# Wider PSUM bank rotation for the first and last tiles, earlier stores of the split Q and K parts, and a reordered start of the feed-forward matmuls

A Trainium2 kernel in raw Bass, reviewed for correctness before it was run.

## The reference

~~~python
import numpy as np
import jax
import jax.numpy as jnp
def _softmax(x, axis=-1):
    return jax.nn.softmax(x, axis=axis)
def _gelu(x):
    return jax.nn.gelu(x, approximate=True)
def _silu(x):
    return jax.nn.silu(x)
def _sigmoid(x):
    return jax.nn.sigmoid(x)
def _layernorm(x, axis=-1, eps=1e-05):
    m = jnp.mean(x, axis=axis, keepdims=True)
    v = jnp.var(x, axis=axis, keepdims=True)
    return (x - m) / jnp.sqrt(v + eps)
def _scatter_add(tgt, idx, src, axis=0):
    return tgt.at[idx].add(src)
def _segment_sum(src, seg, n):
    return jax.ops.segment_sum(src, seg, n)
kernel_name = 'mk_flamingo_gated_d1_seqx_r8_a0ae12'
def setup_inputs(seed: int=0):
    np.random.seed(seed)
    _w = jnp.asarray
    def _rec_inputs():
        import jax
        import jax.numpy as jnp
        _rk = jax.random.key(seed)
        x = -0.0002928 + 1 * jax.random.normal(jax.random.fold_in(_rk, 1), (16, 64, 256), jnp.float32)
        _lenS = 64 - jax.random.randint(jax.random.fold_in(_rk, 7), (16,), 0, max(1, 64 // 4) + 1, jnp.int32)
        _lenS2 = 64 - jax.random.randint(jax.random.fold_in(_rk, 8), (16,), 0, max(1, 64 // 4) + 1, jnp.int32)
        _ctx_2048P = jax.random.normal(jax.random.fold_in(_rk, 11), (16, 16, 256), jnp.float32)
        _ctx_2048c = jax.random.dirichlet(jax.random.fold_in(_rk, 511), 0.3 * jnp.ones((16,), jnp.float32), (16, 64))
        _ctx_2048t = jnp.einsum('bsk,bkd->bsd', _ctx_2048c, _ctx_2048P)
        _ctx_2048t = _ctx_2048t * jax.lax.rsqrt(jnp.mean(jnp.square(_ctx_2048t)) + 1e-12) * 0.953939
        ctx_2048 = -1.39393e-06 + 0.999914 * (_ctx_2048t + 0.3 * jax.random.normal(jax.random.fold_in(_rk, 611), (16, 64, 256), jnp.float32))
        _g = jax.random.normal(jax.random.fold_in(_rk, 9001), (2, 1), jnp.float32)
        _g = jnp.sign(_g) * jnp.maximum(jnp.abs(_g), 1.0) + (_g == 0) * 1.0
        g_xattn = _g[0]
        g_ffn = _g[1]
        return (x, ctx_2048, g_xattn, g_ffn)
    x, ctx_2048, g_xattn, g_ffn = _rec_inputs()
    def _L0_xattn_setup():
        import jax, jax.numpy as jnp
        import numpy as np
        N_HEADS = 8
        ROPE_BASE = 10000.0
        def _rope(x, d):
            t = x.shape[2]
            theta = 1.0 / ROPE_BASE ** (jnp.arange(0, d, 2, dtype=jnp.float32) / d)
            idx = jnp.arange(t, dtype=jnp.float32)[:, None] * theta[None, :]
            idx2 = jnp.concatenate([idx, idx], axis=-1)
            cos = jnp.cos(idx2)[None, None, :, :]
            sin = jnp.sin(idx2)[None, None, :, :]
            x_rope, x_pass = (x[..., :d], x[..., d:])
            d2 = d // 2
            neg_half = jnp.concatenate([-x_rope[..., d2:], x_rope[..., :d2]], axis=-1)
            x_rope = x_rope * cos + neg_half * sin
            return jnp.concatenate([x_rope, x_pass], axis=-1)
        def _proj(W, b, x):
            return jnp.einsum('oc,bct->bot', W, x) + b[None, :, None]
        key = jax.random.key(seed)
        ks = jax.random.split(key, 12)
        B, CH, T = (4, 64, 256)
        s = 1.0 / np.sqrt(CH)
        return {'x': jax.random.normal(ks[0], (B, CH, T), jnp.float32), 'c': jax.random.normal(ks[1], (B, CH, T), jnp.float32), 'Wq': jax.random.normal(ks[2], (CH, CH), jnp.float32) * s, 'bq': jax.random.normal(ks[3], (CH,), jnp.float32) * 0.01, 'Wk': jax.random.normal(ks[4], (CH, CH), jnp.float32) * s, 'bk': jax.random.normal(ks[5], (CH,), jnp.float32) * 0.01, 'Wv': jax.random.normal(ks[6], (CH, CH), jnp.float32) * s, 'bv': jax.random.normal(ks[7], (CH,), jnp.float32) * 0.01, 'Wo': jax.random.normal(ks[8], (CH, CH), jnp.float32) * s, 'bo': jax.random.normal(ks[9], (CH,), jnp.float32) * 0.01}
    _L0_xattn_all = _L0_xattn_setup()
    _L0_xattn_in = {k: v for k, v in _L0_xattn_all.items() if k in ('Wq', 'bq', 'Wk', 'bk', 'Wv', 'bv', 'Wo', 'bo')}
    del _L0_xattn_all
    def _L0_ffn_setup():
        import jax, jax.numpy as jnp
        import numpy as np
        BF16 = jnp.bfloat16
        E4M3 = jnp.float8_e4m3fn
        FEATURES = 256
        HIDDEN = 1024
        B, S = (4, 256)
        def _qdot(x, w, out_dtype=BF16):
            return jnp.dot(x.astype(E4M3), w.astype(E4M3), preferred_element_type=out_dtype)
        key = jax.random.key(seed)
        k1, k2, k3 = jax.random.split(key, 3)
        x = jax.random.normal(k1, (B, S, FEATURES), dtype=BF16)
        w_gating = jax.random.normal(k2, (2, FEATURES, HIDDEN), dtype=jnp.float32) / np.sqrt(FEATURES)
        w_linear = jax.random.normal(k3, (HIDDEN, FEATURES), dtype=jnp.float32) / np.sqrt(HIDDEN)
        return {'x': x, 'w_gating': w_gating, 'w_linear': w_linear}
    _L0_ffn_all = _L0_ffn_setup()
    _L0_ffn_in = {k: v for k, v in _L0_ffn_all.items() if k in ('w_gating', 'w_linear')}
    del _L0_ffn_all
    return {'x': x, 'ctx_2048': ctx_2048, 'g_xattn': g_xattn, 'g_ffn': g_ffn, 'L0_xattn_Wq': _L0_xattn_in['Wq'], 'L0_xattn_bq': _L0_xattn_in['bq'], 'L0_xattn_Wk': _L0_xattn_in['Wk'], 'L0_xattn_bk': _L0_xattn_in['bk'], 'L0_xattn_Wv': _L0_xattn_in['Wv'], 'L0_xattn_bv': _L0_xattn_in['bv'], 'L0_xattn_Wo': _L0_xattn_in['Wo'], 'L0_xattn_bo': _L0_xattn_in['bo'], 'L0_ffn_w_gating': _L0_ffn_in['w_gating'], 'L0_ffn_w_linear': _L0_ffn_in['w_linear']}
def reference(x, ctx_2048, g_xattn, g_ffn, L0_xattn_Wq, L0_xattn_bq, L0_xattn_Wk, L0_xattn_bk, L0_xattn_Wv, L0_xattn_bv, L0_xattn_Wo, L0_xattn_bo, L0_ffn_w_gating, L0_ffn_w_linear):
    import jax
    import jax.numpy as jnp
    def _L0_xattn_ref(x, c, Wq, bq, Wk, bk, Wv, bv, Wo, bo):
        import jax, jax.numpy as jnp
        import numpy as np
        N_HEADS = 8
        ROPE_BASE = 10000.0
        def _rope(x, d):
            t = x.shape[2]
            theta = 1.0 / ROPE_BASE ** (jnp.arange(0, d, 2, dtype=jnp.float32) / d)
            idx = jnp.arange(t, dtype=jnp.float32)[:, None] * theta[None, :]
            idx2 = jnp.concatenate([idx, idx], axis=-1)
            cos = jnp.cos(idx2)[None, None, :, :]
            sin = jnp.sin(idx2)[None, None, :, :]
            x_rope, x_pass = (x[..., :d], x[..., d:])
            d2 = d // 2
            neg_half = jnp.concatenate([-x_rope[..., d2:], x_rope[..., :d2]], axis=-1)
            x_rope = x_rope * cos + neg_half * sin
            return jnp.concatenate([x_rope, x_pass], axis=-1)
        def _proj(W, b, x):
            return jnp.einsum('oc,bct->bot', W, x) + b[None, :, None]
        b, ch, t_t = x.shape
        t_s = c.shape[2]
        h = N_HEADS
        kc = ch // h
        d_rope = int(kc * 0.5)
        q = _proj(Wq, bq, x)
        k = _proj(Wk, bk, c)
        v = _proj(Wv, bv, c)
        q = q.reshape(b, h, kc, t_t).transpose(0, 1, 3, 2)
        k = k.reshape(b, h, kc, t_s).transpose(0, 1, 3, 2)
        v = v.reshape(b, h, kc, t_s).transpose(0, 1, 3, 2)
        q = _rope(q, d_rope)
        k = _rope(k, d_rope)
        scores = jnp.einsum('bhqd,bhkd->bhqk', q, k) / jnp.sqrt(jnp.float32(kc))
        p_attn = jax.nn.softmax(scores, axis=-1)
        out = jnp.einsum('bhqk,bhkd->bhqd', p_attn, v)
        out = out.transpose(0, 1, 3, 2).reshape(b, ch, t_t)
        return _proj(Wo, bo, out)
    def _L0_ffn_ref(x, w_gating, w_linear):
        import jax, jax.numpy as jnp
        import numpy as np
        BF16 = jnp.bfloat16
        E4M3 = jnp.float8_e4m3fn
        FEATURES = 256
        HIDDEN = 1024
        B, S = (4, 256)
        def _qdot(x, w, out_dtype=BF16):
            return jnp.dot(x.astype(E4M3), w.astype(E4M3), preferred_element_type=out_dtype)
        ff_gate = _qdot(x, w_gating[0])
        gate_value = jax.nn.gelu(ff_gate)
        ff1 = _qdot(x, w_gating[1])
        activations = gate_value * ff1
        outputs = _qdot(activations, w_linear)
        return outputs
    x = x + jnp.tanh(g_xattn[0]) * _L0_xattn_ref(_layernorm(x, axis=-1), ctx_2048, L0_xattn_Wq, L0_xattn_bq, L0_xattn_Wk, L0_xattn_bk, L0_xattn_Wv, L0_xattn_bv, L0_xattn_Wo, L0_xattn_bo)
    x = x + jnp.tanh(g_ffn[0]) * _L0_ffn_ref(_layernorm(x, axis=-1), L0_ffn_w_gating, L0_ffn_w_linear)
    return x
_drawn_inputs = setup_inputs
def setup_inputs(seed=0):
    import zlib
    import numpy as np
    out = dict(_drawn_inputs(seed))
    spreads = {}
    factors = {'L0_xattn_bq': 14.107, 'L0_xattn_bk': 20.8, 'L0_xattn_bv': 8.0, 'L0_xattn_bo': 8.0}
    for name, (base, spread) in spreads.items():
        noise = np.random.default_rng([zlib.crc32(name.encode()), seed]).standard_normal(out[name].shape)
        drawn = base * np.exp(spread * noise) if base else spread * noise
        out[name] = jnp.asarray(drawn.astype(out[name].dtype))
    for name, factor in factors.items():
        out[name] = (out[name] * factor).astype(out[name].dtype)
    return out
~~~

## The kernel before

This version passed the check below.

Parts that the change does not touch are left out, as marked.

~~~python
from contextlib import ExitStack
import numpy as np
import concourse.bass as bass
from concourse import mybir
ALU = mybir.AluOpType
ACT = mybir.ActivationFunctionType
AX = mybir.AxisListType
F32 = mybir.dt.float32
BF16 = mybir.dt.bfloat16
I32 = mybir.dt.int32
I16 = mybir.dt.int16
B, CH, T = 16, 64, 256
H, D = 8, 8
HID = 1024
P = 128
TILES = B // 2
UNITS = 2 * H
KC = T // P
EPS = 1e-5
SCORE_SCALE = 1.0 / float(np.sqrt(np.float32(D)))
Q_TERMS = (0, 0, 0, 1, 1, 2)
K_TERMS = (0, 1, 2, 0, 1, 0)
TERMS = len(Q_TERMS)
MAX_ROW = 64
F_CH = HID // P
DIRECT_AT, OUT_AT, TURN_AT, ROTATED_AT, V_AT = 3, 7, 10, 11, 14
PAIRS = F_CH // 2
ROWS = TILES * P
HALF = ROWS // 2
HEAD_ORDER = (0, 2, 4, 6, 1, 3, 5, 7)
# ... lines 31 to 36 left out
def rope_tables():
# ... lines 38 to 43 left out
    return np.tile(cos, (P // D, 1)), np.tile(sin, (P // D, 1))
# ... lines 45 to 47 left out
def flamingo_layer(nc, x, ctx, g_xattn, g_ffn, w_heads, b_heads, wo_bv, w_gating, w_linear, cos_sin, ident, ones, out):
# ... lines 49 to 51 left out
    parts_dram = nc.dram_tensor("parts_dram", (2, 2, P, TERMS, T), BF16, kind="Internal").ap()
    with ExitStack() as stack:
        def sb(name, shape, dt):
            return stack.enter_context(nc.sbuf_tensor(name, shape, dt))
        def sem(name):
            return stack.enter_context(nc.semaphore(name))
# ... lines 58 to 85 left out
        left1 = sb("left1", [P, 2 * T], F32)
        parts = sb("parts", [P, 3, 2 * T], BF16)
        q_exp = [sb(f"q_exp{p}", [P, UNITS * T], BF16) for p in range(2)]
        k_exp = [sb(f"k_exp{p}", [P, UNITS * T], BF16) for p in range(2)]
        v_ext = [sb(f"v_ext{p}", [P, KC * 2 * H, 32], F32) for p in range(2)]
        max_cols = sb("max_cols", [P, 2, UNITS], F32)
        max_parts = sb("max_parts", [P, 2, 2, UNITS], BF16)
        max_rows = sb("max_rows", [2 * UNITS, 2, P], BF16)
        probs = sb("probs", [P, 8, KC * T], F32)
        o_t = sb("o_t", [P, 2, T], F32)
        inv_sum = sb("inv_sum", [P, 2 * T // 32, 2], F32)
# ... lines 97 to 101 left out
        xn_b = sb("xn_b", [P, TILES * T], BF16)
        xn_t = sb("xn_t", [P, 2, KC, HALF], BF16)
        w_stage = [sb(f"w_stage{n}", [P, 2 * HID], F32) for n in range(3)]
        w_pow = [sb(f"w_pow{n}", [P, 2 * HID], F32) for n in range(3)]
        w_sum = sb("w_sum", [P, 2 * HID], F32)
        w_gate8 = sb("w_gate8", [P, KC * HID], BF16)
        w_up8 = sb("w_up8", [P, KC * HID], BF16)
        w_down8 = sb("w_down8", [P, F_CH * T], BF16)
        gelu_b, up_b = [ctx_sb[:, n * ROWS:(n + 1) * ROWS].bitcast(BF16).rearrange("p (m r) -> p m r", m=2)
                        for n in range(2)]
        act_b = sb("act_b", [P, 2, 2 * HALF], BF16)
        act_pow = sb("act_pow", [P, 2, 2 * HALF], BF16)
        act_sum = sb("act_sum", [P, 2, 2 * HALF], BF16)
        act8 = (q_exp[0], k_exp[0])
        ffn_b = xn_sb[:, 0:TILES * T // 2].bitcast(BF16)
        def bank(name):
            return stack.enter_context(nc.psum_tensor(name, [P, 512], F32))
        exp_ps = [bank(f"exp_ps{n}") for n in range(2)]
        max_ps = [bank(f"max_ps{n}") for n in range(2)]
        pv_ps = [bank(f"pv_ps{n}") for n in range(2)]
        misc_a = bank("misc_a")
        misc_b = bank("misc_b")
        ffn_ps = (max_ps, exp_ps)
        def scores_ps(i, u):
            return (exp_ps + max_ps)[u % 4] if is_step(i, TILES - 1) else exp_ps[u % 2]
        turned_max = [bank[0:2 * UNITS, 0:P // 2].bitcast(BF16) for bank in (misc_b, misc_a)]
        down_banks = (*pv_ps, misc_a, misc_b)
        def turned_rows(bank):
            return bank[:].bitcast(BF16).rearrange("p (c r) -> p c r", c=KC)
        x_early = sem("x_early")
        x_loaded = sem("x_loaded")
        w_loaded = sem("w_loaded")
        consts_loaded = sem("consts_loaded")
        g_loaded = sem("g_loaded")
        ones_loaded = sem("ones_loaded")
        wts_loaded = [sem(f"wts_loaded{n}") for n in range(3)]
        wts_pow = sem("wts_pow")
        wts_sum = sem("wts_sum")
        wts_ready = sem("wts_ready")
        zeroed_v = sem("zeroed_v")
        zeroed_p = sem("zeroed_p")
        gates_ready = sem("gates_ready")
        bias_done = sem("bias_done")
        ln1 = sem("ln1")
        xn_ready = sem("xn_ready")
        ctx_early = sem("ctx_early")
# ... lines 148 to 155 left out
        qk_ready = sem("qk_ready")
        part0_ready = sem("part0_ready")
        left_ready = sem("left_ready")
        part1_ready = sem("part1_ready")
        part2_ready = sem("part2_ready")
        parts_stored = sem("parts_stored")
        expanded = [sem(f"expanded{s}") for s in range(2)]
        max_done = sem("max_done")
        reduced = sem("reduced")
        maxt_done = sem("maxt_done")
        maxpart_ready = sem("maxpart_ready")
# ... lines 167 to 194 left out
        EARLY = 2
        W_DMAS = 5
        CONST_DMAS = 5
        PARTS_STORED = 6 * 16
        EXPANDED = 3 * 16
        NEWTON_STEPS = 3
        LN_STEPS = 6 + 4 * NEWTON_STEPS
# ... lines 202 to 207 left out
        def run_steps(eng, step):
# ... lines 209 to 215 left out
            for k in range(TILES - 3, TILES):
                one(k, k)
        def is_step(k, *steps):
            return isinstance(k, int) and k in steps
        def rsqrt_start(eng, s, count, moments, norm):
            value, half, y, _ = norm
            eng.tensor_scalar(value, moments, EPS, None, ALU.add).then_inc(s, 1)
            eng.tensor_scalar(half, moments, EPS, -0.5, ALU.add, ALU.mult).then_inc(s, 1)
            eng.wait_ge(s, count + 1)
            eng.tensor_scalar(y.bitcast(I32), value.bitcast(I32), 1, None, ALU.logical_shift_right).then_inc(s, 1)
            eng.wait_ge(s, count + 3)
            eng.tensor_scalar(y.bitcast(I32), y.bitcast(I32), -1.0, float(0x5F3759DF), ALU.mult, ALU.add).then_inc(s, 1)
        def rsqrt_newton(eng, s, count, norm):
            _, half, y, work = norm
            eng.wait_ge(s, count)
            if y.shape[1] == 1:
                eng.scalar_tensor_tensor(work, y, y, half, ALU.mult, ALU.mult).then_inc(s, 1)
                eng.wait_ge(s, count + 1)
            else:
                eng.tensor_tensor(work, y, y, ALU.mult).then_inc(s, 1)
                eng.wait_ge(s, count + 1)
                count += 1
                eng.tensor_tensor(work, work, half, ALU.mult).then_inc(s, 1)
                eng.wait_ge(s, count + 1)
            eng.scalar_tensor_tensor(y, work, 1.5, y, ALU.add, ALU.mult).then_inc(s, 1)
        def round_hidden(eng, m, ready):
            eng.wait_ge(sum_ready, m + 1)
            at = m % PAIRS * 2 * HALF
            eng.tensor_tensor(act8[m // PAIRS][:, at:at + 2 * HALF], act_sum[:, m % 2], act_pow[:, m % 2],
                              ALU.subtract).then_inc(ready, 1)
        def store(eng, s, b):
# ... lines 247 to 250 left out
        def _(sp):
            def load_tiles(dst, src, first, last, loaded):
                for s in range(2):
                    sp.dma_start(dst[64 * s:64 * s + 64, first * T:last * T].rearrange("c (i t) -> c i t", t=T),
                                 src[s][:, first:last, :]).then_inc(loaded, 16)
            load_tiles(x_sb, x_tiles, 0, EARLY, x_early)
            load_tiles(ctx_sb, ctx_tiles, 0, EARLY, ctx_early)
            sp.wait_ge(w_loaded, 16 * W_DMAS)
            load_tiles(x_sb, x_tiles, EARLY, TILES, x_loaded)
            load_tiles(ctx_sb, ctx_tiles, EARLY, TILES, ctx_loaded)
            sp.wait_ge(zeroed_v, 2)
            for g in range(4):
                sp.dma_start(w_out[32 * g:32 * g + 16, :], wo_bv[16 * g:16 * g + 16, :]).then_inc(consts_loaded, 16)
            sp.dma_start(ident_f[:], ident).then_inc(consts_loaded, 16)
            def fetch_ctx(i, p):
                wait(sp, v_done, i - 1)
                for s in range(2):
                    src = ctx_tiles[s][:, bass.ds(i, 1), :].rearrange("c i t -> c (i t)")
                    sp.dma_start(ctx_v[p][64 * s:64 * s + 64, :], src).then_inc(ctx_v_loaded[p], 16)
            def max_trip(i, p, s):
                sp.wait_ge(maxrow_ready, 2 * i + s + 1)
                sp.dma_start(q_exp[p][MAX_ROW:MAX_ROW + 2, s * H * T:(s + 1) * H * T],
                             max_rows[:, s]).then_inc(max_loaded[s], 16)
            def send_out(i, p):
                part_sems = (part0_ready, part1_ready, part2_ready)
                for part, (first, count) in enumerate(((0, 3), (3, 2), (5, 1))):
                    sp.wait_ge(part_sems[part], i + 1)
                    src = parts[:, part:part + 1, 0:T].broadcast_to((P, count, T))
                    sp.dma_start(parts_dram[p, 0][:, first:first + count, :], src).then_inc(parts_stored, 16)
                for first, count in ((0, 3), (3, 2), (5, 1)):
                    sp.dma_start(parts_dram[p, 1][:, first:first + count, :],
                                 parts[:, 0:count, T:2 * T]).then_inc(parts_stored, 16)
            def bring_in(i, p, s):
                wait(sp, scores_done, UNITS * (i - 2) + H * (s + 1))
                if is_step(i, 1):
                    sp.wait_ge(max_done, H * s + 1)
                side = slice(s * H * T, (s + 1) * H * T)
                sp.dma_start(q_exp[p][MAX_ROW:MAX_ROW + 2, side], zero_rows[:]).then_inc(expanded[s], 16)
                sp.wait_ge(parts_stored, PARTS_STORED * (i + 1))
                for n, dst in enumerate((q_exp[p], k_exp[p])):
                    src = parts_dram[p, n][64 * s:64 * s + 64].rearrange("(u d) a t -> (d a) u t", d=D)
                    sp.dma_start(dst[0:TERMS * D, side].rearrange("r (u t) -> r u t", t=T),
                                 src).then_inc(expanded[s], 16)
            def step(k, par, project, split, maxima, exps, finish):
                if maxima:
                    bring_in(k + 1, 1 - par, 1)
                if exps:
                    max_trip(k, par, 1)
                if split:
                    if is_step(k, -2):
                        sp.wait_ge(zeroed_v, 3)
                        sp.wait_ge(zeroed_p, 3)
                        for p in range(2):
                            sp.dma_start(k_exp[p][MAX_ROW:MAX_ROW + 2, :].bitcast(F32), ones).then_inc(ones_loaded, 16)
                    fetch_ctx(k + 2, par)
                    send_out(k + 2, par)
                    bring_in(k + 2, par, 0)
                if maxima:
                    max_trip(k + 1, 1 - par, 0)
            run_steps(sp, step)
            for b in range(TILES // 2):
                sp.wait_ge(out_ready, b + 1)
                for s in range(2 if b < 2 else 1):
                    store(sp, s, b)
            sp.wait_ge(out_stored, 16 * TILES)
        @block.gpsimd
        def _(pool):
# ... lines 318 to 321 left out
            def load_weights(n):
                if n < 2:
                    src = w_gating[n].rearrange("(c p) f -> p c f", p=P)
                    stage = w_stage[n][:].rearrange("p (c f) -> p c f", c=KC)
                else:
                    src = w_linear.rearrange("(f p) t -> p f t", p=P)
                    stage = w_stage[n][:].rearrange("p (f t) -> p f t", t=T)
                pool.dma_start(stage, src).then_inc(wts_loaded[n], 16)
            def half_of(t, c):
                return t[:, c * HID:(c + 1) * HID]
# ... lines 332 to 340 left out
            def split_parts(i):
                pool.wait_ge(qk_ready, i + 1)
                pool.wait_ge(part0_ready, i + 1)
                wait(pool, part2_ready, i)
                wait(pool, part1_ready, i)
                nc.gpsimd.tensor_tensor(left1[:], qk[:], parts[:, 0, :], ALU.subtract).then_inc(left_ready, 1)
                pool.wait_ge(left_ready, i + 1)
                pool.wait_ge(part1_ready, i + 1)
                nc.gpsimd.tensor_tensor(parts[:, 2, :], left1[:], parts[:, 1, :],
                                        ALU.subtract).then_inc(part2_ready, 1)
            def of_both(t):
                return t.rearrange("p (n t) -> p n t", n=2)
# ... lines 353 to 358 left out
            def rotate_by_sin(i):
# ... lines 360 to 362 left out
                wait(pool, left_ready, i)
                wait(pool, part0_ready, i)
                pool.wait_ge(cos_done, i + 1)
                pool.wait_ge(sin_done, i + 1)
                nc.gpsimd.tensor_tensor(qk[:], by_cos[:], by_sin[:], ALU.add).then_inc(qk_ready, 1)
            norm2_ap = [n[:] for n in norm2]
            def second_newton(i):
                _, half, y, work = norm2_ap
                for n in range(NEWTON_STEPS):
# ... lines 372 to 374 left out
                    pool.wait_ge(ln2, base + 1)
                    nc.gpsimd.tensor_tensor(work, work, half, ALU.mult).then_inc(ln2, 1)
                    pool.wait_ge(ln2, base + 2)
                    nc.gpsimd.tensor_tensor(work, work, one_and_half[:], ALU.add).then_inc(ln2, 1)
# ... lines 379 to 436 left out
        def _(act):
# ... lines 438 to 444 left out
            for n, g in enumerate((g_xattn, g_ffn)):
                act.dma_start(gates[:, n:n + 1], g.broadcast_to((P, 1))).then_inc(g_loaded, 16)
            act.wait_ge(g_loaded, 32)
            nc.scalar.activation(tanh_g[:], gates[:], ACT.Tanh).then_inc(gates_ready, 1)
# ... lines 449 to 457 left out
            def take_rope(i, direct):
                src, dst = (misc_b, rope_a) if direct else (misc_a, rope_b)
                act.wait_ge(proj_done, 4 * i + (2 if direct else 4))
                wait(act, cos_done if direct else sin_done, i)
                for n in range(2):
                    b = 2 * n + (0 if direct else 1)
                    nc.scalar.activation(dst[:, n * T:(n + 1) * T], src[:, n * T:(n + 1) * T], ACT.Identity,
                                         bias=b_proj[:, b:b + 1]).then_inc(rope_done, 1)
            def take_v(i, p):
# ... lines 467 to 470 left out
                for hl in range(2):
                    nc.scalar.copy(dst[:, :, hl, hl * D:(hl + 1) * D], src[:, :, hl, :]).then_inc(v_ready, 1)
            def take_part0(i):
                act.wait_ge(qk_ready, i + 1)
                wait(act, parts_stored, PARTS_STORED * i)
                wait(act, part2_ready, i)
                nc.scalar.copy(parts[:, 0, :], qk[:]).then_inc(part0_ready, 1)
            def take_part1(i):
                act.wait_ge(left_ready, i + 1)
                nc.scalar.copy(parts[:, 1, :], left1[:]).then_inc(part1_ready, 1)
            def take_y(i):
                act.wait_ge(wo_done, i + 1)
# ... lines 483 to 487 left out
            def take_max(i, s):
                act.wait_ge(maxt_done, 2 * i + s + 1)
                wait(act, max_loaded[s], 16 * i)
                nc.scalar.copy(max_rows[:, s], turned_max[s]).then_inc(maxrow_ready, 1)
            def take_turned(n, bank, first, count):
                act.wait_ge(xt_done, n + 1)
                at = slice(first % 4 * P, (first % 4 + count) * P)
                nc.scalar.copy(xn_t[:, first // 4, :, at], turned_rows(bank)[:, :, at]).then_inc(xt_ready, 1)
            def step(k, par, project, split, maxima, exps, finish):
                for u in range(UNITS):
                    if exps:
                        act.wait_ge(scores_done, UNITS * k + u + 1)
                        wait(act, pv_done, 4 * k + u // 4 - 1)
                        nc.scalar.activation(probs[:, u % 8, :], scores_ps(k, u)[:], ACT.Exp,
                                             scale=SCORE_SCALE).then_inc(exp_done, 1)
                    if u == 0 and exps:
                        take_v(k, par)
# ... lines 505 to 522 left out
            run_steps(act, step)
            def gelu(j, slot, chunk):
                act.wait_ge(up_done, j + 1)
                at = slice(chunk * HALF, (chunk + 1) * HALF)
                nc.scalar.activation(gelu_b[:, slot, at], ffn_ps[chunk][0][:], ACT.Gelu_apprx_tanh).then_inc(
                    gelu_ready, 1)
                nc.scalar.copy(up_b[:, slot, at], ffn_ps[chunk][1][:]).then_inc(gelu_ready, 1)
            def take_down(b):
                act.wait_ge(down_done, b + 1)
                nc.scalar.copy(ffn_b[:, cols(b, 2 * T)], down_banks[b][:]).then_inc(ffnb_ready, 1)
            for m in range(2 * PAIRS):
# ... lines 534 to 551 left out
        def _(dve):
            nc.vector.memset(w_proj[:], 0.0).then_inc(zeroed_v, 1)
            nc.vector.memset(w_out[:], 0.0).then_inc(zeroed_v, 1)
            def first_norm(first, count, base):
                tiles = range(first, first + count)
                for i in tiles:
# ... lines 558 to 590 left out
            def max_high(i, s):
                dve.wait_ge(reduced, UNITS * i + H * (s + 1))
                wait(dve, maxt_done, 2 * (i - 1) + s + 1)
                nc.vector.tensor_scalar(max_parts[:, s, 0, :], max_cols[:, s, :], -1.0, None,
# ... lines 595 to 599 left out
            blocks = o_t[:].rearrange("p s t -> p (s t)").rearrange("p (n r) -> p n r", r=32)
            def divide(i, p, part):
                if part == 0:
                    dve.wait_ge(pv_done, 4 * (i + 1))
# ... lines 604 to 627 left out
            def second_apply(i, steps=LN_STEPS):
                dve.wait_ge(ln2, LN_STEPS * i + steps)
                wait(dve, xnb_ready, i)
                nc.vector.tensor_scalar(xn2[:], x_sb[:, cols(i, T)], moments2[:, 0:1], norm2[2][:], ALU.subtract,
                                        ALU.mult).then_inc(xn2_ready, 1)
            def second_powers(i, part):
                dve.wait_ge(xn2_ready, 3 * i + 1 + part)
                if part == 0:
                    nc.vector.tensor_scalar(xn2_pow[:].bitcast(I32), xn2[:].bitcast(I32), F32_EXPONENT, None,
                                            ALU.bitwise_and).then_inc(xn2_ready, 1)
                else:
                    nc.vector.tensor_scalar(xn2_pow[:], xn2_pow[:], E4M3_MAGIC, E4M3_MAGIC * E4M3_MIN_NORMAL,
                                            ALU.mult, ALU.max).then_inc(xn2_ready, 1)
            def weight_powers(n):
                power = w_pow[n][:]
                dve.wait_ge(wts_loaded[n], 16)
                nc.vector.tensor_scalar(power.bitcast(I32), w_stage[n][:].bitcast(I32), F32_EXPONENT, None,
                                        ALU.bitwise_and).then_inc(wts_pow, 1)
                dve.wait_ge(wts_pow, 2 * n + 1)
                nc.vector.tensor_scalar(power, power, E4M3_MAGIC, E4M3_MAGIC * E4M3_MIN_NORMAL, ALU.mult,
                                        ALU.max).then_inc(wts_pow, 1)
            def step(k, par, project, split, maxima, exps, finish):
                for u in range(UNITS):
                    if maxima:
                        i = k + 1
                        s, h = u // H, u % H
                        dve.wait_ge(max_done, UNITS * i + u + 1)
                        if h == 0:
                            wait(dve, maxpart_ready, 4 * (i - 1) + 2 * s + 2)
                        nc.vector.tensor_reduce(max_cols[:, s, 2 * h:2 * h + 2],
                                                max_ps[u % 2][:].rearrange("p (c t) -> p c t", c=KC),
                                                AX.X, ALU.max).then_inc(reduced, 1)
                    if u == 0 and exps:
                        max_low(k, 1)
                    if u == 0 and is_step(k, TILES - 1):
                        weight_powers(2)
                    if u in (2, 3, 4, 5) and finish:
                        divide(k - 1, 1 - par, u - 2)
                    if u == 8 and maxima:
                        max_high(k + 1, 0)
                    if u == 9 and maxima:
                        max_low(k + 1, 0)
                    if u == 9 and finish:
                        second_stats(k - 1)
                    if u == 10 and finish:
                        second_moments(k - 1)
                    if u == 11 and finish:
                        second_guess(k - 1)
                    if u == 14 and finish:
                        second_apply(k - 1)
                    if u == 15 and finish:
                        second_powers(k - 1, 0)
                    if u == 15 and maxima:
                        max_high(k + 1, 1)
                    if u == 15 and finish:
                        second_powers(k - 1, 1)
                if is_step(k, -2):
                    weight_powers(0)
                    weight_powers(1)
            run_steps(dve, step)
            for part in range(4):
                divide(TILES - 1, 1, part)
            def hidden_sum(m):
                dve.wait_ge(act_ready, 3 * m + 3)
                nc.vector.tensor_tensor(act_sum[:, m % 2], act_b[:, m % 2], act_pow[:, m % 2], ALU.add).then_inc(
                    sum_ready, 1)
            def hidden(m):
                product, power = act_b[:, m % 2], act_pow[:, m % 2]
                dve.wait_ge(gelu_ready, 4 * m + 4)
                nc.vector.tensor_tensor(product, gelu_b[:, m % 2], up_b[:, m % 2], ALU.mult).then_inc(act_ready, 1)
                dve.wait_ge(act_ready, 3 * m + 1)
# ... lines 699 to 727 left out
            output(3)
        @block.tensor
        def _(pe):
            pe.wait_ge(w_loaded, 16 * W_DMAS)
            def project_bias():
                pe.wait_ge(consts_loaded, 16 * CONST_DMAS)
                pe.wait_ge(v_ready, 2)
                for s in range(2):
                    mm = nc.tensor.matmul(misc_b[64 * s:64 * s + 64, 0:1], w_o, bv_sb, start=True, stop=True)
                mm.then_inc(bias_done, 1)
            def project_part(i, direct, of_k):
                dst, n = (misc_b, 0) if direct else (misc_a, 1)
                if of_k:
                    pe.wait_ge(ctx_early if is_step(i, *range(EARLY)) else ctx_loaded, 32)
                    nc.tensor.matmul(dst[:, T:2 * T], w_proj[:, (2 + n) * P:(3 + n) * P], ctx_sb[:, cols(i, T)],
                                     start=True, stop=True).then_inc(proj_done, 1)
                else:
                    pe.wait_ge(xn_ready, i + 1)
                    nc.tensor.matmul(dst[:, 0:T], w_proj[:, n * P:(n + 1) * P], xn_sb[:, cols(i, T)], start=True,
                                     stop=True).then_inc(proj_done, 1)
            def project_v(i, p):
                pe.wait_ge(ctx_v_loaded[p], 16 * (i - p) + 32)
                for c in range(KC):
                    mm = nc.tensor.matmul(misc_b[:, c * P:(c + 1) * P], ctx_v[p][:, c * P:(c + 1) * P],
                                          w_proj[:, 4 * P:5 * P],
                                          start=True, stop=True)
                mm.then_inc(v_done, 1)
            def maximum_scores(i, p, u):
                wait(pe, reduced, UNITS * i + u - 1)
                for c in range(KC):
                    mm = nc.tensor.matmul(max_ps[u % 2][:, c * T:(c + 1) * T],
                                          q_exp[p][:, u * T + c * P:u * T + (c + 1) * P],
                                          k_exp[p][:, u * T:(u + 1) * T], start=True, stop=True)
                mm.then_inc(max_done, 1)
            def scores(i, p, u):
                if is_step(i, TILES - 1) and u >= 2:
                    if u < 4:
                        pe.wait_ge(reduced, UNITS * TILES)
                    else:
                        pe.wait_ge(exp_done, UNITS * i + u - 3)
                else:
                    wait(pe, exp_done, UNITS * i + u - 1)
                at = (u // H * H + HEAD_ORDER[u % H]) * T
                for c in range(KC):
                    mm = nc.tensor.matmul(scores_ps(i, u)[:, c * T:(c + 1) * T],
                                          k_exp[p][:, at + c * P:at + (c + 1) * P],
                                          q_exp[p][:, at:at + T], start=True, stop=True)
                mm.then_inc(scores_done, 1)
            def weigh(i, p, n):
                s, hl = n // 2, n % 2
                pe.wait_ge(exp_done, UNITS * i + 4 * n + 4)
                if n == 0:
                    pe.wait_ge(v_ready, 2 * (i + 1))
                    wait(pe, ot_ready, i - 1)
                for c in range(KC):
                    for g in range(4):
                        mm = nc.tensor.matmul(pv_ps[p][32 * g:32 * g + 32, s * T:(s + 1) * T],
                                              v_ext[p][:, (c * 2 + s) * H + 2 * g + hl, :],
                                              probs[:, (4 * n + g) % 8, c * T:(c + 1) * T],
                                              start=(hl == 0 and c == 0), stop=(hl == 1 and c == KC - 1))
                mm.then_inc(pv_done, 1)
            def turn_maxima(i, s):
                if is_step(i, 0) and s == 0:
                    pe.wait_ge(zeroed_v, 10)
                pe.wait_ge(maxpart_ready, 4 * i + 2 * s + 2)
                nc.tensor.transpose(turned_max[s], max_parts[:, s].rearrange("p j u -> p (j u)"),
                                    ident_b[:]).then_inc(maxt_done, 1)
            def out_projection(i):
                pe.wait_ge(onorm_ready, i + 1)
                for s in range(2):
                    mm = nc.tensor.matmul(misc_a[64 * s:64 * s + 64, 0:T], w_o, o_norm[:, s, :], start=True,
                                          stop=True)
                mm.then_inc(wo_done, 1)
            def turn_rows(bank, first, count):
                pe.wait_ge(xnb_ready, first + count)
                for c in range(KC):
                    for i in range(first, first + count):
                        mm = nc.tensor.transpose(turned_rows(bank)[:, c, i % 4 * P:(i % 4 + 1) * P],
                                                 xn_b[:, i * T + c * P:i * T + (c + 1) * P], ident_b[:])
                mm.then_inc(xt_done, 1)
            def step(k, par, project, split, maxima, exps, finish):
                def capped(i, by):
                    return by * (min(i, TILES - 1) + 1) if isinstance(i, int) else by * (i + 1)
                for u in range(UNITS):
                    if maxima:
# ... lines 813 to 821 left out
                    if u == 1 and finish:
                        weigh(k - 1, 1 - par, 3)
                    if u == 2 and exps:
                        wait(pe, rope_done, capped(k + 2, 4))
                        wait(pe, y_ready, k - 1)
                        turn_maxima(k, 1)
                    if u == 1 and is_step(k, 0):
                        project_bias()
                    if u == DIRECT_AT and project:
                        if is_step(k, 0):
                            pe.wait_ge(gates_ready, 2)
                        wait(pe, rope_done, 4 * (k + 3))
# ... lines 834 to 841 left out
                        if project:
                            pe.wait_ge(rope_done, 4 * (k + 3) + 2)
                        wait(pe, v_ready, 2 * (k + 1))
                        turn_maxima(k + 1, 0)
                    if u == ROTATED_AT and project:
                        wait(pe, rope_done, 4 * (k + 3))
                        wait(pe, maxrow_ready, 2 * (k + 1))
                        wait(pe, y_ready, k)
                        project_part(k + 3, False, False)
                    if u == ROTATED_AT + 1 and project:
                        project_part(k + 3, False, True)
                    if u == V_AT and maxima:
                        wait(pe, maxrow_ready, 2 * (k + 1) + 1)
                        project_v(k + 1, 1 - par)
                    if u == 3 and is_step(k, TILES - 1):
                        pe.wait_ge(v_ready, 2 * TILES)
                        turn_rows(misc_b, 0, 4)
                    if u in (5, 9, 13) and exps:
                        weigh(k, par, (u - 5) // 4)
            run_steps(pe, step)
            def gate_and_up(j, f, half, slot):
                wait(pe, gelu_ready, 2 * (j - 1))
                for w, dst in zip((w_gate8, w_up8), ffn_ps[slot]):
                    for c in range(KC):
                        mm = nc.tensor.matmul(dst[:], w[:, bass.ds(f * P + c * HID, P)], xn_t[:, half, c, :],
                                              start=(c == 0), stop=(c == KC - 1))
                mm.then_inc(up_done, 1)
            def down(at, bank):
                for f in range(F_CH):
                    mm = nc.tensor.matmul(bank[:, 0:T], act8[:, bass.ds(at + f * HALF, P)],
                                          w_down8[:, f * T:(f + 1) * T], start=(f == 0), stop=(f == F_CH - 1))
                mm.then_inc(down_done, 1)
            weigh(TILES - 1, 1, 3)
            def gate_and_up(j, f, half, slot):
                wait(pe, gelu_ready, 2 * (j - 1))
                for w, dst in zip((w_gate8, w_up8), ffn_ps[slot]):
                    for c in range(KC):
                        mm = nc.tensor.matmul(dst[:], w[:, bass.ds(f * P + c * HID, P)], xn_t[:, half, c, :],
                                              start=(c == 0), stop=(c == KC - 1))
                mm.then_inc(up_done, 1)
            def down(m):
                half, first = m // PAIRS, 2 * (m % PAIRS)
                if m < 2 * PAIRS - 1:
                    pe.wait_ge(act8_ready, m + 1)
                else:
                    pe.wait_ge(last_act8_ready, 1)
                for n in range(TILES // 2):
                    for f in (first, first + 1):
                        at = f * HALF + n * P
                        mm = nc.tensor.matmul(down_banks[half * 2 + n // 2][:, n % 2 * T:(n % 2 + 1) * T],
                                              act8[half][:, at:at + P],
                                              w_down8[:, f * T:(f + 1) * T], start=(f == 0 and n % 2 == 0),
                                              stop=(f == F_CH - 1 and n % 2 == 1))
                    if first + 2 == F_CH and n % 2 == 1:
                        mm.then_inc(down_done, 1)
            pe.wait_ge(wts_ready, 4)
            pe.wait_ge(xt_ready, 1)
            for m in range(2 * PAIRS):
                for n in range(2):
                    gate_and_up(2 * m + n, 2 * (m % PAIRS) + n, m // PAIRS, n)
                    if m == 0 and n == 1:
                        pe.wait_ge(maxrow_ready, 2 * TILES)
                        out_projection(TILES - 1)
                if m == 2:
                    pe.wait_ge(wts_ready, 6)
                    pe.wait_ge(ot_ready, TILES)
                if m == PAIRS - 1:
                    pe.wait_ge(y_ready, TILES)
                    turn_rows(misc_a, TILES - 1, 1)
                if m > 2:
                    down(m - 3)
                if m == 1:
                    turn_rows(misc_b, TILES // 2, TILES // 2 - 1)
                if m == PAIRS - 1:
                    pe.wait_ge(xt_ready, 3)
            down(2 * PAIRS - 3)
            down(2 * PAIRS - 2)
            down(2 * PAIRS - 1)
def kernel(x, ctx_2048, g_xattn, g_ffn, L0_xattn_Wq, L0_xattn_bq, L0_xattn_Wk, L0_xattn_bk, L0_xattn_Wv, L0_xattn_bv,
           L0_xattn_Wo, L0_xattn_bo, L0_ffn_w_gating, L0_ffn_w_linear):
    import concourse.bacc as bacc
    from concourse.bass_utils import run_bass_kernel_spmd
    partner = rope_partner()
    cos, sin = rope_tables()
    def column(b):
        return np.asarray(b).reshape(CH, 1)
    def turned(w):
        return np.asarray(w).T
    heads = (L0_xattn_Wq, np.asarray(L0_xattn_Wq)[partner], L0_xattn_Wk, np.asarray(L0_xattn_Wk)[partner], L0_xattn_Wv)
    biases = (L0_xattn_bq, np.asarray(L0_xattn_bq)[partner], L0_xattn_bk, np.asarray(L0_xattn_bk)[partner], L0_xattn_bo)
    ins = {
# ... lines 933 to 937 left out
        "cos_sin": np.stack([cos, sin], axis=1), "ident": np.eye(P, dtype=np.float32),
        "ones": np.full((2, UNITS * T // 2), TWO_BF16_ONES, dtype=np.float32),
    }
    nc = bacc.Bacc("TRN2", target_bir_lowering=False, num_devices=1)
    arrays = {f"in_{name}": np.ascontiguousarray(a) for name, a in ins.items()}
    args = [nc.dram_tensor(name, a.shape, mybir.dt.from_np(a.dtype), kind="ExternalInput").ap()
            for name, a in arrays.items()]
    out = nc.dram_tensor("out", (B, CH, T), F32, kind="ExternalOutput").ap()
# ... lines 946 to 948 left out
~~~

## The change

The change removes stalls at both ends of the attention pipeline. The first tile's maximum scores rotate through all four score banks while the exponential banks are still idle. The last tile's scores take the maximum banks first, so that pair is released first and the first feed-forward matmul can start before the last two exponentials and the last value matmul. Each K part is stored as soon as the part it needs exists, rather than after all three parts, and a shadowed pair of duplicate definitions is removed.

~~~diff
--- before.py
+++ after.py
@@ -122,9 +122,11 @@
         misc_a = bank("misc_a")
         misc_b = bank("misc_b")
         ffn_ps = (max_ps, exp_ps)
         def scores_ps(i, u):
-            return (exp_ps + max_ps)[u % 4] if is_step(i, TILES - 1) else exp_ps[u % 2]
+            return (max_ps + exp_ps)[u % 4] if is_step(i, TILES - 1) else exp_ps[u % 2]
+        def maxima_ps(i, u):
+            return (max_ps + exp_ps)[u % 4] if is_step(i, 0) else max_ps[u % 2]
         turned_max = [bank[0:2 * UNITS, 0:P // 2].bitcast(BF16) for bank in (misc_b, misc_a)]
         down_banks = (*pv_ps, misc_a, misc_b)
         def turned_rows(bank):
             return bank[:].bitcast(BF16).rearrange("p (c r) -> p c r", c=KC)
@@ -271,16 +273,22 @@
                 sp.wait_ge(maxrow_ready, 2 * i + s + 1)
                 sp.dma_start(q_exp[p][MAX_ROW:MAX_ROW + 2, s * H * T:(s + 1) * H * T],
                              max_rows[:, s]).then_inc(max_loaded[s], 16)
             def send_out(i, p):
-                part_sems = (part0_ready, part1_ready, part2_ready)
-                for part, (first, count) in enumerate(((0, 3), (3, 2), (5, 1))):
-                    sp.wait_ge(part_sems[part], i + 1)
-                    src = parts[:, part:part + 1, 0:T].broadcast_to((P, count, T))
-                    sp.dma_start(parts_dram[p, 0][:, first:first + count, :], src).then_inc(parts_stored, 16)
-                for first, count in ((0, 3), (3, 2), (5, 1)):
-                    sp.dma_start(parts_dram[p, 1][:, first:first + count, :],
-                                 parts[:, 0:count, T:2 * T]).then_inc(parts_stored, 16)
+                def store_terms(of_k, first, count, part, part_count):
+                    src = parts[:, part:part + part_count, of_k * T:(of_k + 1) * T]
+                    if part_count < count:
+                        src = src.broadcast_to((P, count, T))
+                    sp.dma_start(parts_dram[p, of_k][:, first:first + count, :], src).then_inc(parts_stored, 16)
+                sp.wait_ge(part0_ready, i + 1)
+                store_terms(0, 0, 3, 0, 1)
+                store_terms(1, 5, 1, 0, 1)
+                sp.wait_ge(part1_ready, i + 1)
+                store_terms(0, 3, 2, 1, 1)
+                store_terms(1, 3, 2, 0, 2)
+                sp.wait_ge(part2_ready, i + 1)
+                store_terms(0, 5, 1, 2, 1)
+                store_terms(1, 0, 3, 0, 3)
             def bring_in(i, p, s):
                 wait(sp, scores_done, UNITS * (i - 2) + H * (s + 1))
                 if is_step(i, 1):
                     sp.wait_ge(max_done, H * s + 1)
@@ -654,9 +662,9 @@
                         dve.wait_ge(max_done, UNITS * i + u + 1)
                         if h == 0:
                             wait(dve, maxpart_ready, 4 * (i - 1) + 2 * s + 2)
                         nc.vector.tensor_reduce(max_cols[:, s, 2 * h:2 * h + 2],
-                                                max_ps[u % 2][:].rearrange("p (c t) -> p c t", c=KC),
+                                                maxima_ps(i, u)[:].rearrange("p (c t) -> p c t", c=KC),
                                                 AX.X, ALU.max).then_inc(reduced, 1)
                     if u == 0 and exps:
                         max_low(k, 1)
                     if u == 0 and is_step(k, TILES - 1):
@@ -752,20 +760,22 @@
                                           w_proj[:, 4 * P:5 * P],
                                           start=True, stop=True)
                 mm.then_inc(v_done, 1)
             def maximum_scores(i, p, u):
-                wait(pe, reduced, UNITS * i + u - 1)
+                wait(pe, reduced, UNITS * i + u - (3 if is_step(i, 0) else 1))
                 for c in range(KC):
-                    mm = nc.tensor.matmul(max_ps[u % 2][:, c * T:(c + 1) * T],
+                    mm = nc.tensor.matmul(maxima_ps(i, u)[:, c * T:(c + 1) * T],
                                           q_exp[p][:, u * T + c * P:u * T + (c + 1) * P],
                                           k_exp[p][:, u * T:(u + 1) * T], start=True, stop=True)
                 mm.then_inc(max_done, 1)
             def scores(i, p, u):
-                if is_step(i, TILES - 1) and u >= 2:
-                    if u < 4:
+                if is_step(i, TILES - 1):
+                    if u < 2:
                         pe.wait_ge(reduced, UNITS * TILES)
                     else:
                         pe.wait_ge(exp_done, UNITS * i + u - 3)
+                elif is_step(i, 0) and u < 2:
+                    pe.wait_ge(reduced, UNITS)
                 else:
                     wait(pe, exp_done, UNITS * i + u - 1)
                 at = (u // H * H + HEAD_ORDER[u % H]) * T
                 for c in range(KC):
@@ -859,25 +869,15 @@
                     if u in (5, 9, 13) and exps:
                         weigh(k, par, (u - 5) // 4)
             run_steps(pe, step)
             def gate_and_up(j, f, half, slot):
-                wait(pe, gelu_ready, 2 * (j - 1))
+                if j < 2:
+                    pe.wait_ge(exp_done, UNITS * TILES - 2 * (1 - j))
+                else:
+                    pe.wait_ge(gelu_ready, 2 * (j - 1))
                 for w, dst in zip((w_gate8, w_up8), ffn_ps[slot]):
                     for c in range(KC):
-                        mm = nc.tensor.matmul(dst[:], w[:, bass.ds(f * P + c * HID, P)], xn_t[:, half, c, :],
-                                              start=(c == 0), stop=(c == KC - 1))
-                mm.then_inc(up_done, 1)
-            def down(at, bank):
-                for f in range(F_CH):
-                    mm = nc.tensor.matmul(bank[:, 0:T], act8[:, bass.ds(at + f * HALF, P)],
-                                          w_down8[:, f * T:(f + 1) * T], start=(f == 0), stop=(f == F_CH - 1))
-                mm.then_inc(down_done, 1)
-            weigh(TILES - 1, 1, 3)
-            def gate_and_up(j, f, half, slot):
-                wait(pe, gelu_ready, 2 * (j - 1))
-                for w, dst in zip((w_gate8, w_up8), ffn_ps[slot]):
-                    for c in range(KC):
-                        mm = nc.tensor.matmul(dst[:], w[:, bass.ds(f * P + c * HID, P)], xn_t[:, half, c, :],
+                        mm = nc.tensor.matmul(dst[:], w[:, c * HID + f * P:c * HID + (f + 1) * P], xn_t[:, half, c, :],
                                               start=(c == 0), stop=(c == KC - 1))
                 mm.then_inc(up_done, 1)
             def down(m):
                 half, first = m // PAIRS, 2 * (m % PAIRS)
@@ -898,8 +898,10 @@
             pe.wait_ge(xt_ready, 1)
             for m in range(2 * PAIRS):
                 for n in range(2):
                     gate_and_up(2 * m + n, 2 * (m % PAIRS) + n, m // PAIRS, n)
+                    if m == 0 and n == 0:
+                        weigh(TILES - 1, 1, 3)
                     if m == 0 and n == 1:
                         pe.wait_ge(maxrow_ready, 2 * TILES)
                         out_projection(TILES - 1)
                 if m == 2:
~~~

## The check

The check is the build for the chip, then a run in the instruction-level simulator with its race detector on. The run must end, and the outputs must be finite and agree with the reference within bounds. The ways it can end:

A. it passes
B. a data race: two accesses to the same memory (SBUF, PSUM or DRAM) that nothing orders, a PSUM bank conflict among them
C. a semaphore race: a wait that different increments can meet, or an increment or clear that is not ordered with a wait and can change what the wait sees
D. deadlock or hang: instructions wait on each other for ever, whether the build finds the cycle, the simulator stops, or the run times out
E. NaN or inf turns up in an output or on the way
F. wrong values: finite, but they differ from the reference by more than the check allows
G. a read of memory that was never written or still holds another tile's data, or an access out of bounds
H. the build refuses the kernel: no space, an operand or instruction that the hardware rules do not allow, or a check of the builder such as low-precision accumulation
I. the chip stops the program with an error

## The review, before the run

**First-tile maxima in four banks.** `maxima_ps(0, u)` is `(max_ps + exp_ps)[u % 4]`, and the PE writer and the DVE reader call the same function. Bank `u % 4` was last read by reduce `u - 4`, which makes `reduced` equal `u - 3`. The new wait asks for exactly that. Units 0 to 3 touch fresh banks.

Tile 1 returns to `max_ps[u % 2]`. Its u=0 waits for `reduced >= 15` and its u=1 for 16. The last tile 0 uses of these banks were units 12 and 13, released at counts 13 and 14.

`scores(0, u)` writes `exp_ps[u]` for u=0 and 1. The last maxima there were units 14 and 15, released at 15 and 16, and `pe.wait_ge(reduced, UNITS)` waits for 16. From u=2 the old `exp_done` wait holds. Tile 0 is reached with integer indices, because the prologue already tests `is_step(k, -2)` and `is_step(k, 0)`.

**Last-tile scores.** Units 0 and 1 use `max_ps` and wait for `reduced >= 128`, which is every reduce. Units 2 and 3 use `exp_ps` and wait for `exp_done >= 111` and 112. Tile 6's units 14 and 15 produce exactly those counts. For u=4 the wait is 113, which is unit 0 of tile 7, the previous user of `max_ps[0]`. ACT reads through the same `scores_ps`.

The wait on 128 now precedes `weigh(TILES - 2, ..., 3)`. DVE's step 6 divides tile 5, whose last weigh was in PE step 6. Its sixteenth reduce therefore needs nothing from PE step 7, and no cycle forms.

**Part stores.** The Q slots are 0–2 from part 0, 3–4 from part 1 and 5 from part 2. The K slots are 5 from part 0, 3–4 from parts 0 and 1, and 0–2 from parts 0 to 2. These match `Q_TERMS` and `K_TERMS`. There are still six DMAs, so `PARTS_STORED = 6 * 16` holds. Every source part is covered by its ready wait.

K rows of `parts_dram[p]` are now overwritten from `part0_ready` on. Q rows already were. The earlier reads, `bring_in(i - 2)`, count in `expanded`, three DMAs per side. PE should have consumed that by unit 8 of the maxima in step i-3, before the rotated projection at `ROTATED_AT` = 11 that feeds `qk_ready` and then part 0. The exact wait line is not shown, but Q depended on the same chain. In `parts`, `take_part0` still waits for all earlier stores, and parts 1 and 2 follow it through `left_ready`.

**Feed-forward start.** `gate_and_up(0)` writes `ffn_ps[0] = max_ps`. The last tile's units 12 and 13 sit there, and the wait is `128 - 2 = 126`, so both exponentials have finished. ACT may still read `exp_ps` for units 14 and 15, which are different banks. The Trainium skill's "PSUM — Partial Sum Buffer" puts collisions at bank by quadrant, so there is no conflict. `gate_and_up(1)` waits for 128. From j=2 the `gelu_ready` wait is unchanged.

The moved `weigh(TILES - 1, 1, 3)` still waits for all 128 exponentials and reads `probs[4:8]`, which nothing rewrites. It accumulates onto `pv_ps[1]`, which the interposed matmuls do not touch. It still precedes `out_projection(TILES - 1)`, which needs the divide that waits for `pv_done`.

GELU may now run before the last weigh. Its outputs alias `ctx_sb`, last read by PE K projections long before `up_done`. `act8` aliases `q_exp[0]` and `k_exp[0]`, while tile 7 uses index 1. The slice that replaces `bass.ds` has the same bounds, and the removed definitions were shadowed.

**Least trusted place.** The `wts_ready >= 4` and `xt_ready >= 1` waits now stand before the last weigh. A producer that needed `pv_done` 32 would deadlock, and part of the pool and ACT code is hidden. What is visible argues against it. The last-tile exponentials need at most `pv_done` 30. The row turn is issued at PE unit 3 of the last step. The powers for weights 0 and 1 are made at step -2. Both waits already preceded the last output projection.

**Numerics.** The matmul operands and the order of accumulation are unchanged.

Chances: A 90%, B 3%, C 1%, D 3%, E 0.5%, F 1%, G 0.5%, H 0.5%, I 0.5%.

Forecast: A.

## The result

The version passed the check.

## Which parts matter

Each of these was run through the same check:

- the change without its part at lines 275 to 282 (from `part_sems = (part0_ready, part1_ready, part2_ready)`) of the kernel before: passed the check
- the change without its part at lines 658 to 758 (from `max_ps[u % 2][:].rearrange("p (c t) -> p c t", c=KC),`) of the kernel before: passed the check
- the change without its part at lines 863 to 902 (from `wait(pe, gelu_ready, 2 * (j - 1))`) of the kernel before: passed the check

## Why

The version passed, and so did three versions that each left out one part of the change. Those three parts therefore do not need one another. The swapped order in `scores_ps` and its new waits in `scores` were not tried alone.

**Maxima of tile 0.** `maxima_ps` gives units 0 to 15 the bank `(max_ps + exp_ps)[u % 4]`, and both the matmul and `tensor_reduce` call it. A bank was last reduced for unit u - 4, which leaves `reduced` at u - 3. The wait `UNITS * i + u - (3 if is_step(i, 0) else 1)` asks for exactly that. Tile 1 returns to two banks and waits for 15 and then 16, while units 12 and 13 released those banks at 13 and 14. With `u - 3` on a later tile, which has only two banks, PE could overwrite a bank before its reduce (not run). Changing only the writer or only the reader would send the reduce to a different bank for half of tile 0's units (not run).

**Handing the banks over.** Units 14 and 15 of tile 0's maxima sit in `exp_ps`. `pe.wait_ge(reduced, UNITS)` holds `scores(0, 0)` and `scores(0, 1)` until both are reduced. Whether a wait in the left-out lines of the PE step would have ordered this anyway is not settled. With the maxima part left out, this wait is stricter than needed, and that version passed.

On tile 7, units 0 and 1 write `max_ps` after `reduced` is 128. Units 2 and 3 write `exp_ps` after `exp_done` is 111 and 112, which tile 6's units 14 and 15 produce. Unit 4 waits for 113, the exponential that read `max_ps[0]`.

The wait for 128 closes no cycle. In DVE step 6, `divide` stands before the sixteenth reduce and waits for `pv_done` 24. PE reaches that count in its own step 6, at `weigh(k - 1, 1 - par, 3)`, before step 7 waits for 128.

**First feed-forward banks.** `gate_and_up(0)` writes `max_ps` after `exp_done` is 126. With the swapped order, tile 7's units 12 and 13 are the last in `max_ps`, and units 14 and 15 are in `exp_ps`, so 126 is enough. The old order put units 14 and 15 in `max_ps`, and there 126 would let PE write a bank that ScalarE still reads (not run). The number and the order belong together. With the feed-forward part left out, the earlier `weigh` waits for 128 before any gate matmul, and that version passed as well.

**The moved `weigh(TILES - 1, 1, 3)`.** It continues the accumulation in `pv_ps[1]` with `start` false. The matmuls now ahead of it write `max_ps`. By the Trainium skill's "PSUM — Partial Sum Buffer", a starting matmul clears accumulate bits only in its own bank, so the partial sum survives.

In code order PE waits for `wts_ready` and `xt_ready`, then runs `gate_and_up(0)`, then this `weigh`, which brings `pv_done` to 32. The exponentials that `gate_and_up(0)` needs wait for at most `pv_done` 30, and `weigh(7, 1, 2)` brings it to 31 inside the steps. The passing run shows that the producers in the left-out lines do not need 32 first.

**Part stores.** Q slots 0–2, 3–4 and 5 still take parts 0, 1 and 2. K slot 5 takes part 0, slots 3–4 take parts 0 and 1, and slots 0–2 take all three, as `K_TERMS` requires. There are six DMAs before and after, so `PARTS_STORED = 6 * 16` still means that all have landed. A K store placed ahead of its last part's wait would have raced with the engine that writes that part (not run).

The order between K rows stored early and the loads of tile i - 2 passes through lines left out above. The race detector found nothing there. No run shows whether the change saves time.

## On a chip

A simulator pass leaves open the time actually saved and the behaviour under real timing, and no chip run is shown. The Trainium skill's "PSUM — Partial Sum Buffer" says that two engines on one bank and quadrant at once raise an error on the chip; the code keeps the new overlap of PE with ScalarE on different banks.

## The review in hindsight

The forecast was right. The deciding steps were the counts: four banks against `u - 3`, tile 7's units 12 and 13 against 126, and the exponentials' limit of `pv_done` 30 against the moved `weigh`. Together they closed the bank reuse and the cycle that the new order might have made.

The least trusted place, the two waits ahead of the moved `weigh`, was sensibly chosen, because some producers lie in left-out lines. It turned out harmless with the move; with the feed-forward part left out, the `weigh` stands ahead of both waits and the question does not arise.

One link was used without being stated as a dependency. The review says that units 12 and 13 sit in `max_ps`, but not that this holds only because `scores_ps` was turned round in the same change. For the K rows it said that PE "should have consumed" the earlier loads. That was fair, since the wait line is not shown, and the race detector found nothing against it.

## What to carry to other kernels

When a rotation goes from two buffers to four for only some trips, recompute the wait distance for those trips and count the last user of every buffer where the rotation changes back. When a wait is relaxed to a smaller count, name the buffer that each remaining unfinished unit occupies, because the count is only valid for that order. When DMAs that share one semaphore are reordered, check that their number and the waited total still agree and that each follows the last part it reads.
